# A change to a kernel

A Trainium2 kernel in raw Bass. Each change is traced through the code before it is run; then its result is given, and at the end why.

## The inputs

From the reference program:

~~~python
kernel_name = 'mk_gnn_ffn_d2_gnn_r16_41ebc5'
~~~

The reference program's inputs, by name, type and shape:

~~~text
x: float32 [6250, 256]
src: int32 [100000]
dst: int32 [100000]
edge_weight: float32 [100000]
L0_gnn_weight_l: float32 [256, 256]
L0_gnn_bias_l: float32 [256]
L0_gnn_weight_r: float32 [256, 256]
L0_gnn_bias_r: float32 [256]
L0_ffn_Wr: float32 [256, 8]
L0_ffn_br: float32 [8]
L0_ffn_W1: float32 [8, 256, 256]
L0_ffn_b1: float32 [8, 256]
L0_ffn_g1: float32 [8, 256]
L0_ffn_be1: float32 [8, 256]
L0_ffn_m1: float32 [8, 256]
L0_ffn_v1: float32 [8, 256]
L0_ffn_W2: float32 [8, 256, 256]
L0_ffn_b2: float32 [8, 256]
L0_ffn_g2: float32 [8, 256]
L0_ffn_be2: float32 [8, 256]
L0_ffn_m2: float32 [8, 256]
L0_ffn_v2: float32 [8, 256]
L0_ffn_Wo: float32 [8, 256, 256]
L0_ffn_bo: float32 [8, 256]
L1_gnn_weight: float32 [256, 256]
L1_gnn_bias: float32 [256]
L1_ffn_router_w: float32 [32, 256]
L1_ffn_router_b: float32 [32]
L1_ffn_W1: float32 [32, 256, 64]
L1_ffn_b1: float32 [32, 64]
L1_ffn_W2: float32 [32, 64, 256]
L1_ffn_b2: float32 [32, 256]
~~~

## The kernel

This version passes the check below. Parts that the changes do not touch are left out, as marked.

~~~python
import itertools
import math
from contextlib import ExitStack
import numpy as np
import concourse.bass as bass
from concourse import mybir
F32 = mybir.dt.float32
F32R = mybir.dt.float32r
BF16 = mybir.dt.bfloat16
I32 = mybir.dt.int32
U32 = mybir.dt.uint32
ALU = mybir.AluOpType
# ... lines 13 to 29 left out
EDGE_TILES = 784
# ... lines 31 to 45 left out
CB = 8
BLOCKS = EDGE_TILES // CB
CAP = 48
SB = 7
SBATCHES = BLOCKS // SB
# ... lines 51 to 54 left out
EARLY = 3
BEHIND = tuple(tuple(b for b in (EARLY + 2 * g, EARLY + 2 * g + 1) if b < SBATCHES) for g in range(GROUPS))
# ... lines 57 to 63 left out
def build(nc, x, src, dst, wgt, wl, wr, bl, br, gw, gbr, w1, b1, g1, be1, m1, v1,
          w2, b2, g2, be2, m2, v2, wo, bo, lw, lb, rw, rb, mw1, mb1r, mw2, mb2, out):
    ctx = ExitStack()
    with ctx:
# ... lines 68 to 165 left out
        with ExitStack() as c1:
# ... lines 167 to 189 left out
            s_hotb = sem("s_hotb")
# ... lines 191 to 201 left out
            s_rcopy = sem("s_rcopy")
# ... lines 203 to 208 left out
            with ExitStack() as cc, nc.Block() as block:
# ... lines 210 to 225 left out
                tile_f = sb1("tile_f", [P, EDGE_TILES])
                key_f = sb1("key_f", [P, EDGE_TILES])
                lag, same = w0_f, rel_f
                rank = sb1("rank", [P, EDGE_TILES])
                hotb = sb1("hotb", [P, EDGE_TILES, NTILES], BF16)
                upper_f = sb1("upper_f", [P, P])
                upper = sb1("upper", [P, P], BF16)
                ones_b = sb1("ones_b", [P, 1], BF16)
                chosen = sb1("chosen", [P, SB * CB, NTILES])
                slot_hot = sb1("slot_hot", [P, VRING, CB, CAP])
                values = sb1("values", [P, VRING, CB, 2 * NTILES])
                runs = sb1("runs", [2 * NTILES, 2, SB, CAP])
                tile_i = sb1("tile_i", [2 * NTILES, 2, NTILES], I32)
                tile_m = sb1("tile_m", [2 * NTILES, 2, NTILES])
                par_i = sb1("par_i", [2 * NTILES, 1], I32)
                half = sb1("half", [2 * NTILES, 1])
                own = sb1("own", [2 * NTILES, 1])
                same_m = sb1("same_m", [2 * NTILES, 2 * NTILES])
                less_m = sb1("less_m", [2 * NTILES, 2 * NTILES])
                scan = [sb1(f"scan{b}", [2 * NTILES, BLOCKS + 1]) for b in range(2)]
                total = sb1("total", [2 * NTILES, BLOCKS])
                list_at = sb1("list_at", [2 * NTILES, 1])
                home = sb1("home", [2 * NTILES, 1])
                offs = sb1("offs", [2 * NTILES, BLOCKS])
                off_i = sb1("off_i", [2 * NTILES, BLOCKS], I32)
                dev = sb1("dev", [2 * NTILES, 2])
                zeros = chosen[:, :, :].rearrange("p c b -> p (c b)")[:, 0:2 * LIST // P]
                def edge_rows(buf, i):
                    flat = buf[0:TR, :, :].rearrange("r a b -> r (a b)")
                    return flat[:, i * GT * P:(i + 1) * GT * P].rearrange("r (j p) -> r j p", j=GT)
                rows_in = (edge_rows(base, 0).bitcast(I32), edge_rows(base, 1).bitcast(I32), edge_rows(hbuf, 0))
                rows_f = (edge_rows(xnt, 0), edge_rows(xnt, 1))
                rows_back = [[edge_rows(buf, v) for v in range(2)] for buf in (hbuf, base)]
                @block.gpsimd
                def _(pool):
                    nc.gpsimd.memset(zeros, 0.0).then_inc(s_zero, 1)
                    nc.gpsimd.memset(ident[:, :], 0.0).then_inc(s_idx, 1)
                    nc.gpsimd.memset(lower[:, :], 1.0).then_inc(s_idx, 1)
                    nc.gpsimd.memset(upper_f[:, :], 1.0).then_inc(s_idx, 1)
                    nc.gpsimd.memset(half[:, :], 1.0).then_inc(s_idx, 1)
                    pool.wait_ge(s_idx, 4)
                    nc.gpsimd.affine_select(out=ident[:, :], in_=ident[:, :], compare_op=ALU.not_equal,
                                            fill=1.0, base=0, pattern=[[-1, P]],
                                            channel_multiplier=1).then_inc(s_const, 1)
                    nc.gpsimd.affine_select(out=lower[:, :], in_=lower[:, :], compare_op=ALU.is_gt,
                                            fill=0.0, base=0, pattern=[[-1, P]],
                                            channel_multiplier=1).then_inc(s_const, 1)
                    nc.gpsimd.affine_select(out=upper_f[:, :], in_=upper_f[:, :], compare_op=ALU.is_gt,
                                            fill=0.0, base=0, pattern=[[1, P]],
                                            channel_multiplier=-1).then_inc(s_const, 1)
                    nc.gpsimd.affine_select(out=half[:, :], in_=half[:, :], compare_op=ALU.is_gt,
                                            fill=0.0, base=1 - NTILES, pattern=[[0, 1]],
                                            channel_multiplier=1).then_inc(s_const, 1)
                    nc.gpsimd.iota(idx_p[:, :], pattern=[[0, 1]], base=ROWS,
                                   channel_multiplier=1).then_inc(s_const, 1)
                    nc.gpsimd.iota(iota_i[:, :], pattern=[[1, NTILES]], base=0,
                                   channel_multiplier=0).then_inc(s_const, 1)
                    nc.gpsimd.iota(par_i[:, :], pattern=[[0, 1]], base=0,
                                   channel_multiplier=1).then_inc(s_const, 1)
                    nc.gpsimd.iota(tile_i[:, :, :], pattern=[[0, 2], [1, NTILES]], base=0,
                                   channel_multiplier=0).then_inc(s_const, 1)
                    first = node_i[:, :].rearrange("p (t j) -> p t j", t=NTILES)
                    nc.gpsimd.iota(first[:, :, 0:REACH], pattern=[[P, NTILES], [0, REACH]], base=-P,
                                   channel_multiplier=0).then_inc(s_const, 1)
                    nc.gpsimd.iota(first[:, :, REACH:], pattern=[[P, NTILES], [0, EDGE_TILES // NTILES - REACH]],
                                   base=0, channel_multiplier=0).then_inc(s_const, 1)
                    nc.gpsimd.memset(ones[:, :], 1.0).then_inc(s_const, 1)
                    def keys(k):
                        if k >= VRING:
                            wait_apart(pool, s_perm, k - VRING + 1)
                        cols = slice(k * CB, k * CB + CB)
                        nc.gpsimd.tensor_tensor(values[:, k % VRING, :, 0:NTILES], hotb[:, cols, :],
                                                key_f[:, cols].unsqueeze(2).broadcast_to([P, CB, NTILES]),
                                                ALU.mult).then_inc(s_bv, 1)
                    def place(k):
                        l = k % LISTS
                        if k >= LISTS:
                            wait_apart(pool, s_listed[l], 16 * (k // LISTS))
                        nc.gpsimd.indirect_dma_start(
                            starts[l], bass.IndirectOffsetOnAxis(off_i[:, k:k + 1], 0),
# ... lines 306 to 323 stand in the diff
                        sp.dma_start(rows_in[n], a.rearrange("(j r p) -> r j p", r=TR, p=P)).then_inc(s_eload, 16)
                    sp.dma_start(wlr[:, :, 0, :], wl.rearrange("(f p) d -> p f d", p=P)).then_inc(s_w1, 16)
                    sp.dma_start(wlr[:, :, 1, :], wr.rearrange("(f p) d -> p f d", p=P)).then_inc(s_w1, 16)
                    sp.dma_start(biases[:, 0, :], bl.partition_broadcast(P)).then_inc(s_w1, 16)
                    sp.dma_start(biases[:, 1, :], br.partition_broadcast(P)).then_inc(s_w1, 16)
                    sp.dma_start(xb[0][:, :, :], node_rows(x, 0)).then_inc(s_xin[0], 16)
                    for g in range(GROUPS):
                        b = g % 2
                        if g + 1 < GROUPS:
                            if g:
                                wait_apart(sp, s_add1, g * GT)
                            sp.dma_start(xb[1 - b][:, :, :], node_rows(x, g + 1)).then_inc(s_xin[1 - b], 16)
                        wait_apart(sp, s_hcopy, g * GT + GT)
                        sp.dma_start(node_rows(h_tab[0], g), hbuf[:, :, :]).then_inc(s_hst, 16)
                        wait_apart(sp, s_add2, g + 1)
                        sp.dma_start(node_rows(acc_tab[0][0], g), base[:, :, :]).then_inc(s_bst, 16)
                        if g == 0:
                            wait_apart(sp, s_ecol, 3 * GT)
                            sp.dma_start(edge_tab, edge_cols[:, :]).then_inc(s_spill, 16)
                    for l in range(LISTS):
                        wait_apart(sp, s_listed[l], 16 * (BLOCKS // LISTS))
                    sp.wait_ge(s_hst, 16 * GROUPS)
                    sp.wait_ge(s_bst, 16 * GROUPS)
                    sp.wait_ge(s_spill, 16)
                    for l in range(LISTS):
                        for v in range(2):
                            sp.dma_start(rows_back[l][v], lists[l][v * LIST:v * LIST + E_PAD]
                                         .rearrange("(j r p) -> r j p", r=TR, p=P)).then_inc(s_lload, 16)
                @block.scalar
                def _(act):
                    act.wait_ge(s_zero, 1)
                    for l in range(LISTS):
                        act.dma_start(lists[l].rearrange("(p n) -> p n", p=P), zeros).then_inc(s_ezero, 16)
                    for n, col in enumerate((src_f, dst_f, wgt_f)):
                        for j in range(GT):
                            act.wait_ge(s_etr, n * GT + j + 1)
                            nc.scalar.activation(col[:, j * TR:(j + 1) * TR],
                                                 bank[(n * GT + j) % 2][:, 0:TR], ACT.Copy).then_inc(s_ecol, 1)
                    def group(g):
                        for k in range(GT):
                            act.wait_ge(ln1.tr, g * GT + k + 1)
                            if g:
                                act.wait_ge(s_mm, g * GT)
                            nc.scalar.activation(xnt[:, :, k * P:(k + 1) * P], transposed(k),
                                                 ACT.Copy).then_inc(ln1.xt, 1)
                        if g + 1 < GROUPS:
                            ln_root(act, g + 1, ln1)
                        if g:
                            act.wait_ge(s_hst, g * 16)
                        for k in range(GT):
                            act.wait_ge(s_mm, g * GT + k + 1)
                            nc.scalar.activation(hbuf[:, k, :], bank[2 + k % 2][:, 0:D],
                                                 ACT.Copy).then_inc(s_hcopy, 1)
                    def weights(k):
                        if k >= VRING:
                            act.wait_ge(s_perm, k - VRING + 1)
                        for c in range(CB):
                            e = k * CB + c
                            last = nc.scalar.activation(values[:, k % VRING, c, NTILES:2 * NTILES], hotb[:, e, :],
                                                        ACT.Copy, scale=wgt_f[:, e:e + 1])
                        last.then_inc(s_bw, 1)
                    def run_copy(b):
                        act.wait_ge(s_perm, b * SB + SB)
                        if b >= 2:
                            for l in range(LISTS):
                                act.wait_ge(s_listed[l], 16 * (((b - 1) * SB + 1 - l) // LISTS))
                        nc.scalar.activation(runs[:, b % 2, :, :].rearrange("p i r -> p (i r)"),
                                             bank[7][0:2 * NTILES, 0:SB * CAP], ACT.Copy).then_inc(s_rcopy, 1)
                    def front(b):
                        act.wait_ge(s_hotb, b + 1)
                        for i in range(VRING):
                            weights(b * SB + i)
                        if b:
                            run_copy(b - 1)
                    def rest(b):
                        for i in range(VRING, SB):
                            weights(b * SB + i)
                    for b in range(EARLY):
                        front(b)
                        if b == EARLY - 1:
                            ln_root(act, 0, ln1)
                        rest(b)
                    for g in range(GROUPS):
                        for b in BEHIND[g][:1]:
                            front(b)
                        if not BEHIND[g]:
                            run_copy(SBATCHES - 1)
# ... lines 411 to 415 left out
                    for n, col in enumerate((key_f, w0_f)):
                        for j in range(GT):
                            act.wait_ge(s_etr, (3 + n) * GT + j + 1)
                            if n == 0 and j == 0:
                                act.wait_ge(s_bv, BLOCKS)
# ... lines 421 to 423 left out
                def _(pe):
# ... lines 425 to 436 left out
                    def counts(b):
                        pe.wait_ge(s_hotb, b + 1)
                        for k in range(b * SB, b * SB + SB):
# ... lines 440 to 443 left out
                        if b == SBATCHES - 1:
                            last.then_inc(s_cnt, 1)
                    def offsets():
                        pe.wait_ge(s_scan, SCANS + 2)
                        nc.tensor.matmul(bank[4][0:2 * NTILES, 0:BLOCKS], same_m[:, :], scan[SCANS % 2][:, 0:BLOCKS],
                                         start=True, stop=False)
                        nc.tensor.matmul(bank[4][0:2 * NTILES, 0:BLOCKS], less_m[:, :], total[:, :],
                                         start=False, stop=True).then_inc(s_offp, 1)
                        pe.wait_ge(s_off, 4)
                        nc.tensor.matmul(bank[4][0:2 * NTILES, BLOCKS:BLOCKS + 1], ones[0:2 * NTILES, 0:2 * NTILES],
                                         far_n[0:2 * NTILES, 0:1], start=True, stop=True).then_inc(s_offp, 1)
                    def prefix(b):
                        pe.wait_ge(s_hotb, b + 1)
                        if b:
                            pe.wait_ge(s_sel, b)
                        for i in range(SB):
                            k = b * SB + i
# ... lines 461 to 464 left out
                    def permute(b):
                        if b:
                            pe.wait_ge(s_rcopy, b)
                        for i in range(SB):
                            k = b * SB + i
# ... lines 470 to 488 left out
                    for b in range(5, SBATCHES):
# ... lines 490 to 495 left out
                    for g in range(GROUPS):
# ... lines 497 to 509 left out
                        for b in BEHIND[g]:
                            if b + 1 < SBATCHES:
# ... lines 512 to 522 left out
                def _(dve):
# ... lines 524 to 552 left out
                    CHUNK = SB * CB
                    def one_hot(b):
                        cols = slice(b * CHUNK, b * CHUNK + CHUNK)
                        nc.vector.tensor_tensor(hotb[:, cols, :], tile_f[:, cols].unsqueeze(2).broadcast_to([P, CHUNK, NTILES]),
                                                iota_b[:, :].unsqueeze(1).broadcast_to([P, CHUNK, NTILES]),
                                                ALU.is_equal).then_inc(s_hotb, 1)
# ... lines 559 to 577 left out
                    def run_offsets():
                        dve.wait_ge(s_cnt, 1)
                        nc.vector.tensor_copy(scan[0][:, 1:], bank[5][0:2 * NTILES, 0:BLOCKS]).then_inc(s_scan, 1)
                        for j in range(SCANS):
# ... lines 582 to 584 left out
                            nc.vector.tensor_tensor(b[:, d:], a[:, d:], a[:, 0:BLOCKS + 1 - d], ALU.add).then_inc(s_scan, 1)
                        dve.wait_ge(s_scan, SCANS + 1)
                        ends = scan[SCANS % 2]
                        nc.vector.tensor_copy(total[:, :], ends[:, BLOCKS:BLOCKS + 1].broadcast_to([2 * NTILES, BLOCKS])).then_inc(s_scan, 1)
                        dve.wait_ge(s_offp, 1)
                        first_offs = bank[4][0:2 * NTILES, 0:BLOCKS]
# ... lines 591 to 601 left out
                        nc.vector.tensor_scalar(dev[:, 0:1], bank[4][0:2 * NTILES, BLOCKS:BLOCKS + 1], 1.0, None,
# ... lines 603 to 643 left out
                    def ranks(b):
# ... lines 645 to 648 left out
                        above = bank[6][:, 0:SB * NTILES].rearrange("p (i t) -> p i t", i=SB)
                        nc.vector.tensor_tensor(chosen[:, :, :].rearrange("p (i c) t -> p i c t", c=CB),
                                                hotb[:, cols, :].rearrange("p (i c) t -> p i c t", c=CB),
                                                above.unsqueeze(2).broadcast_to([P, SB, CB, NTILES]),
# ... lines 653 to 658 left out
                    def slots(b, i):
                        k = b * SB + i
# ... lines 661 to 667 left out
                    for i in range(SB):
# ... lines 669 to 672 left out
                    for i in range(SB):
# ... lines 674 to 679 left out
                    for i in range(SB):
# ... lines 681 to 688 left out
                    for g in range(GROUPS):
# ... lines 690 to 696 left out
                        for b in BEHIND[g]:
                            if b != BEHIND[g][0]:
                                ranks(b)
                            for i in range(VRING if b == BEHIND[g][0] else 0, SB):
# ... lines 701 to 1996 left out
~~~

## The check

Each version is built for the chip and then run in the instruction-level simulator with its race detector on. The run must end, and the outputs must be finite and agree with the reference within bounds. A version can fail by a data race, a semaphore race, a deadlock, NaN or inf, wrong values, a read of memory that it has not written, or a refusal by the build. The simulator fills memory that was never written with NaN and refuses most reads of bytes that still belong to an earlier tile.

## Change 1, to the kernel above

~~~diff
--- before.py
+++ after.py
@@ -306,18 +306,21 @@
                             runs[:, k // SB % 2, k % SB, :], None,
                             compute_op=ALU.add).then_inc(s_listed[l], 16)
                     pool.wait_ge(s_key, 5)
-                    for b in range(SBATCHES + 1):
-                        if b < SBATCHES:
-                            pool.wait_ge(s_hotb, b + 1)
-                            for i in range(SB):
-                                keys(b * SB + i)
-                        if b == EARLY - 1:
+                    def placed(k):
+                        return max(0, (k + 1 - EARLY * SB) * (BLOCKS - SB) // (BLOCKS - EARLY * SB))
+                    for k in range(BLOCKS):
+                        if k % SB == 0:
+                            pool.wait_ge(s_hotb, k // SB + 1)
+                        keys(k)
+                        if k == EARLY * SB - 1:
                             pool.wait_ge(s_off, 7)
                             pool.wait_ge(s_ezero, 16 * LISTS)
-                        for p in () if b < EARLY - 1 else (0,) if b == EARLY - 1 else (1, 2) if b == EARLY else (b - 1,):
-                            pool.wait_ge(s_rcopy, p + 1)
-                            for i in range(SB):
-                                place(p * SB + i)
+                        for p in range(placed(k - 1), placed(k)):
+                            pool.wait_ge(s_rcopy, p // SB + 1)
+                            place(p)
+                    pool.wait_ge(s_rcopy, SBATCHES)
+                    for p in range(BLOCKS - SB, BLOCKS):
+                        place(p)
                 @block.sync
                 def _(sp):
                     for n, a in enumerate((src, dst, wgt)):
~~~

### Trace

1. The diff has one hunk, in the GpSimd block.
 - The loop over batches `for b in range(SBATCHES + 1)` becomes a loop over blocks `k`. Each trip issues `keys(k)`, which writes `values[:, k % VRING, :, 0:NTILES]` and increments `s_bv`.
 - A new function `placed(k)` decides how many `place(p)` calls have been issued after block k. Each reads `runs` and `off_i`, writes `starts[l]` in DRAM, and increments `s_listed[l]` by 16.
 - The waits on `s_rcopy` are moved.
 - A tail places the last SB blocks after `wait_ge(s_rcopy, SBATCHES)`.

2. Constants: BLOCKS = 784 // 8 = 98, SB = 7, SBATCHES = 14, EARLY * SB = 21. `rows_back` has one pair per buffer of `(hbuf, base)` and is indexed by `l`, so LISTS = 2. The definition of VRING is left out. `front` covers `range(VRING)` and `rest` covers `range(VRING, SB)`, so VRING is at most 7, and below 7 if `rest` does anything.

3. Are all blocks placed exactly once? `placed(k) = max(0, (k - 20) * 91 // 77)`, which is (k-20)*13//11.
 - k = 0 to 20 gives 0.
 - k = 21 gives 1, k = 22 gives 2, k = 24 gives 4, k = 25 gives 5, k = 26 gives 7.
 - k = 60 gives 47, and k = 97 gives 91.
 The ranges `range(placed(k - 1), placed(k))` tile 0..90 and the tail does 91..97. The order of p stays ascending, so the count in `wait_apart(pool, s_listed[l], 16 * (k // LISTS))` still matches the preceding placements of that list.

4. Are `off_i` and the zeroed lists ready before the first place? At k = 20 the queue meets `wait_ge(s_off, 7)` and `wait_ge(s_ezero, 16 * LISTS)`. The first place follows `keys(21)`. The old code also waited there after `keys(20)`, so nothing earlier is moved behind these waits.

5. Is `runs` filled before a place reads it? `place(p)` comes after `s_rcopy >= p // SB + 1`. The ScalarE increments `s_rcopy` once per `run_copy`, in order. For p = 46 the wait is 7, which covers `run_copy(6)`. For the tail it is 14. The read is ordered.

6. Is a slot of `runs` overwritten before its places finish? `run_copy(b)` waits for `s_listed[l]` at 16 * (((b-1)*7 + 1 - l) // 2). For b = 2 this is 64 for list 0 and 48 for list 1, that is 4 + 3 = 7 placements: the whole of batch 0. The reuse is guarded. The guard also means that `run_copy(2)` cannot go on before places 0..6 have been issued and landed.

7. The new question is whether GpSimd can reach place(6). Its queue is in order, and `keys(k)` for k >= VRING stands behind `wait_apart(pool, s_perm, k - VRING + 1)`. Taking that as a wait for k - VRING + 1 permuted blocks, which the matching `act.wait_ge(s_perm, k - VRING + 1)` in `weights` supports, `keys(21 + VRING)` needs `s_perm` at 22, so block 21 must be permuted.

8. Block 21 is the first of batch 3. `permute(3)` opens with `pe.wait_ge(s_rcopy, 3)`. The third increment of `s_rcopy` is `run_copy(2)`, called from `front(3)`. By step 6 it needs places 0..6. So places 0..6 must all be issued before `keys(21 + VRING)`.

9. Places issued before `keys(21 + VRING)` number `placed(20 + VRING)` = VRING * 13 // 11:
 - VRING = 2 gives 2.
 - VRING = 3 gives 3.
 - VRING = 4 gives 4.
 - VRING = 5 gives 5.
 - VRING = 6 gives 7.
 - VRING = 7 gives 8.
 Seven are needed. With VRING of 5 or less the cycle closes. GpSimd waits at `keys(21 + VRING)` for `s_perm` 22; TensorE waits in `permute(3)` for `s_rcopy` 3; ScalarE waits in `run_copy(2)` for `s_listed` 64 and 48; and those increments belong to places behind the stuck wait on GpSimd. No other block issues `place`.

10. The old order against the same cycle: `place(0..6)` stood after `keys(20)`, before `keys(21)`, and of the run copies waited only for `run_copy(0)`. So `run_copy(2)` was free before any key of batch 3. The next need, places 0..13 for `permute(4)`, arises at `keys(28 + VRING)`, and batches 1 and 2 were placed after `keys(27)`. The old order therefore closes the question for every VRING.

11. Would a ring of 6 or 7 survive later? For batch 4, 14 places are needed before `keys(28 + VRING)`: (7 + VRING)*13//11 is 15 at VRING = 6. For batch 5, 21 are needed: (14 + 6)*13//11 = 23. The lead grows afterwards, so batch 3 is the tight point and the result turns on VRING.

12. What do printed lines say of VRING? `front(b)` issues weights for i < VRING, whose largest wait is `s_perm >= b*SB`, then calls `run_copy(b - 1)`, and `rest(b)` issues the remainder. VectorE has the same split, `range(VRING if b == BEHIND[g][0] else 0, SB)`. With VRING = 7 these remainders would be empty, which makes a ring shorter than a batch likely. Only exactly 6 or the degenerate 7 escapes; the line with the value is left out.

13. Can a place be asked for too early at the other end? After `keys(97)`, place(90) needs `run_copy(12)`, which needs `s_perm` 91 and `front(13)`. Keys to 97 are already issued, so no cycle comes from this side. At k = 26 place(6) needs, of the run copies, only `run_copy(0)`, and at k = 27 place(7) needs `run_copy(1)`, which is in `front(2)`.

14. Hazards on `values` and `key_f`: `keys` keeps its `s_perm` wait and its increment of `s_bv`, and `act.wait_ge(s_bv, BLOCKS)` still counts 98. `s_hotb` is awaited at k % 7 == 0 with k // 7 + 1, which is 1 at k = 0 and 14 at k = 91. No race appears.

15. Data and ordering hold, but the placements are paced too slowly just after block 21. For any ring of up to 5 slots, batch 0 is not fully placed when GpSimd stalls on the ring, and the circular wait is certain on every schedule. The forecast is a deadlock, with the remaining doubt in the unseen VRING.

Verdict before the run: it deadlocks (chance of passing: 21 in 100).

### Result

The version deadlocked.

~~~text
DeadlockException: Deadlock detected!
simulate(): machine quiescent with 14 timeline(s) still parked — deadlock:
  Core 0: PE waits for ACT, ACT waits for PL, PL waits for PE.
  The program has branches, so an instruction said to be still to come may never run.
  Core 0: PE is stuck at I-3253 (Matmult, kernel.py:161): ln1_xt (Sem149) is 0 and must be >= 1. ACT I-1318 (Activation, kernel.py:370) would add 1, but comes 2 instructions after I-1315, where ACT is stuck; 48 more instructions would add to it.
  Core 0: ACT is stuck at I-1315 (EventSemaphore, just before kernel.py:393): s_listed0 (Sem136) is 32 and must be >= 64. PL I-173 (DMACopy, kernel.py:304) would add 16, but comes 4 instructions after I-166, where PL is stuck; 46 more instructi
~~~

## Trying a fix

Steps 8 and 9 found it: ACT's s_listed0, 32 of 64, is run_copy(2)'s wait; PL's keys wait holds the missing place. PE stops earlier, at ln1_xt. A likely ring of four also starves batch 4: 13 of 14. placed needs a batch's head start after block 20.

~~~diff
--- before.py
+++ after.py
@@ -308,5 +308,7 @@
                     pool.wait_ge(s_key, 5)
                     def placed(k):
-                        return max(0, (k + 1 - EARLY * SB) * (BLOCKS - SB) // (BLOCKS - EARLY * SB))
+                        if k < EARLY * SB - 1:
+                            return 0
+                        return SB + (k + 1 - EARLY * SB) * (BLOCKS - 2 * SB) // (BLOCKS - EARLY * SB)
                     for k in range(BLOCKS):
                         if k % SB == 0:
~~~

The patched `placed` gives 7 after block 20, 14 after block 27 and 91 after block 97, so batches 0 and 1 are issued before any key of batches 3 and 4. The later lead stays sufficient. Places of batch 1 now wait for `run_copy(1)` from block 21, which needs only 14 permuted blocks, and place 14 waits at block 28 for `run_copy(2)`. The left-out ordering on TensorE and VectorE is the remaining risk. Chance of passing: 88 in 100.

The patched version passed the check.

The run confirms that the patch cures the circular wait; no chip ran it. It keeps the per-block pacing and gives up only the spreading of batch 0, whose seven places again follow `keys(20)` in one burst. The 13 of 14 for batch 4 rests on a guessed ring of four, since the line with VRING is left out, and no run showed that shortage alone. "Needs only 14 permuted blocks" counts just the `s_perm` wait: `run_copy(1)` in `front(2)` also stands behind `s_hotb` at 3.

## Why change 1 failed

The rule comes from the code: engines that run in order must not wait on one another in a circle. A placement that frees a slot of `runs` has to be issued before the `keys` wait that depends on that slot. In the first kernel `place(0)` to `place(6)` followed `keys(20)`, ahead of every key of batch 3. A chip would hang too, since its engines wait on the same semaphores (not run).

The trace in hindsight. Steps 6 to 9 decided it. Step 9 is false in one member: "TensorE waits in `permute(3)` for `s_rcopy` 3". TensorE had stopped earlier, at a Matmult that needs the `ln1` copies which ScalarE issues after `run_copy(2)`. The cycle of three engines is otherwise the reported one.

The result narrows the doubt of steps 12 and 15: two landed places of list 0 mean three or four places issued, which by the table of step 9 is a ring of 3 or 4. The missing place four instructions after the stuck one fits 4.

Step 11 tested batch 4 only for a ring of 6; its own expression gives 13 of 14 at 4, so with that ring, moving only the missing places of batch 0 ahead of the stuck wait would not have been enough. Steps 7 and 12 rested on left-out lines, the body of `wait_apart` and the value of VRING.

To carry over. When work on an in-order engine is re-paced by a formula, count how many items it has issued at each ring wait, and compare that with what the other engines need before they can free the ring, including any unrelated work queued behind the blocked instruction.
